# Schedule of the GpSimd split of the next batch's activations inside the attention loop

A Trainium2 kernel in raw Bass, reviewed for correctness before it was run.

## The reference

~~~python
import numpy as np
import jax
import jax.numpy as jnp
def _softmax(x, axis=-1):
    return jax.nn.softmax(x, axis=axis)
def _gelu(x):
    return jax.nn.gelu(x, approximate=True)
def _silu(x):
    return jax.nn.silu(x)
def _sigmoid(x):
    return jax.nn.sigmoid(x)
def _layernorm(x, axis=-1, eps=1e-05):
    m = jnp.mean(x, axis=axis, keepdims=True)
    v = jnp.var(x, axis=axis, keepdims=True)
    return (x - m) / jnp.sqrt(v + eps)
def _scatter_add(tgt, idx, src, axis=0):
    return tgt.at[idx].add(src)
def _segment_sum(src, seg, n):
    return jax.ops.segment_sum(src, seg, n)
kernel_name = 'mk_seq_postln_d1_jaxref_r2_fc9136'
def setup_inputs(seed: int=0):
    np.random.seed(seed)
    _w = jnp.asarray
    def _L0_attn_setup():
        import jax, jax.numpy as jnp
        import numpy as np
        import math
        D_MODEL = 512
        N_HEADS = 16
        D_HEAD = D_MODEL // N_HEADS
        LSR_RANK = 32
        B, T = (4, 1024)
        key = jax.random.key(seed)
        ks = jax.random.split(key, 11)
        s = 1.0 / math.sqrt(D_MODEL)
        x = jax.random.normal(ks[0], (B, T, D_MODEL), dtype=jnp.float32)
        Wq = jax.random.uniform(ks[1], (D_MODEL, D_MODEL), minval=-s, maxval=s)
        bq = jax.random.uniform(ks[2], (D_MODEL,), minval=-s, maxval=s)
        Wk = jax.random.uniform(ks[3], (D_MODEL, D_MODEL), minval=-s, maxval=s)
        bk = jax.random.uniform(ks[4], (D_MODEL,), minval=-s, maxval=s)
        Wv = jax.random.uniform(ks[5], (D_MODEL, D_MODEL), minval=-s, maxval=s)
        bv = jax.random.uniform(ks[6], (D_MODEL,), minval=-s, maxval=s)
        Wo = jax.random.uniform(ks[7], (D_MODEL, D_MODEL), minval=-s, maxval=s)
        bo = jax.random.uniform(ks[8], (D_MODEL,), minval=-s, maxval=s)
        Wq_lsr = jax.random.normal(ks[9], (N_HEADS, D_HEAD, LSR_RANK)) / math.sqrt(D_HEAD)
        Wk_lsr = jax.random.normal(ks[10], (N_HEADS, D_HEAD, LSR_RANK)) / math.sqrt(D_HEAD)
        return {'x': x, 'Wq': Wq, 'bq': bq, 'Wk': Wk, 'bk': bk, 'Wv': Wv, 'bv': bv, 'Wo': Wo, 'bo': bo, 'Wq_lsr': Wq_lsr, 'Wk_lsr': Wk_lsr}
    _L0_attn_in = _L0_attn_setup()
    def _L0_ffn_setup():
        import jax, jax.numpy as jnp
        import numpy as np
        import math
        B, L, D = (4, 2048, 512)
        F = 2048
        E = 16
        CAP_FACTOR = 1.0
        EPS = 1e-05
        key = jax.random.key(seed)
        ks = jax.random.split(key, 8)
        std = 0.02
        return {'x': jax.random.normal(ks[0], (B, L, D), dtype=jnp.float32), 'norm_weight': jnp.ones((D,), dtype=jnp.float32), 'router_weight': jax.random.normal(ks[1], (E, D), dtype=jnp.float32) * std, 'router_bias': jnp.zeros((E,), dtype=jnp.float32), 'fc1_weight': jax.random.normal(ks[2], (E, F, D), dtype=jnp.float32) * std, 'fc1_bias': jnp.zeros((E, F), dtype=jnp.float32), 'fc2_weight': jax.random.normal(ks[3], (E, D, F), dtype=jnp.float32) * std, 'fc2_bias': jnp.zeros((E, D), dtype=jnp.float32)}
    _L0_ffn_in = _L0_ffn_setup()
    _d = {'L0_attn_x': _L0_attn_in['x'], 'L0_attn_Wq': _L0_attn_in['Wq'], 'L0_attn_bq': _L0_attn_in['bq'], 'L0_attn_Wk': _L0_attn_in['Wk'], 'L0_attn_bk': _L0_attn_in['bk'], 'L0_attn_Wv': _L0_attn_in['Wv'], 'L0_attn_bv': _L0_attn_in['bv'], 'L0_attn_Wo': _L0_attn_in['Wo'], 'L0_attn_bo': _L0_attn_in['bo'], 'L0_attn_Wq_lsr': _L0_attn_in['Wq_lsr'], 'L0_attn_Wk_lsr': _L0_attn_in['Wk_lsr'], 'L0_ffn_norm_weight': _L0_ffn_in['norm_weight'], 'L0_ffn_router_weight': _L0_ffn_in['router_weight'], 'L0_ffn_router_bias': _L0_ffn_in['router_bias'], 'L0_ffn_fc1_weight': _L0_ffn_in['fc1_weight'], 'L0_ffn_fc1_bias': _L0_ffn_in['fc1_bias'], 'L0_ffn_fc2_weight': _L0_ffn_in['fc2_weight'], 'L0_ffn_fc2_bias': _L0_ffn_in['fc2_bias']}
    _x0 = _d['L0_attn_x']
    _d['L0_attn_x'] = jax.random.normal(jax.random.fold_in(jax.random.key(seed), 1), (8, 1024, 512), dtype=_x0.dtype)
    del _x0
    return _d
def reference(L0_attn_x, L0_attn_Wq, L0_attn_bq, L0_attn_Wk, L0_attn_bk, L0_attn_Wv, L0_attn_bv, L0_attn_Wo, L0_attn_bo, L0_attn_Wq_lsr, L0_attn_Wk_lsr, L0_ffn_norm_weight, L0_ffn_router_weight, L0_ffn_router_bias, L0_ffn_fc1_weight, L0_ffn_fc1_bias, L0_ffn_fc2_weight, L0_ffn_fc2_bias):
    def _L0_attn_ref(x, Wq, bq, Wk, bk, Wv, bv, Wo, bo, Wq_lsr, Wk_lsr):
        import jax, jax.numpy as jnp
        import numpy as np
        import math
        D_MODEL = 512
        N_HEADS = 16
        D_HEAD = D_MODEL // N_HEADS
        LSR_RANK = 32
        B, T = (4, 1024)
        Bq, Tq, _ = x.shape
        def split_heads(y):
            return y.reshape(Bq, Tq, N_HEADS, D_HEAD).transpose(0, 2, 1, 3)
        q = split_heads(x @ Wq.T + bq)
        k = split_heads(x @ Wk.T + bk)
        v = split_heads(x @ Wv.T + bv)
        q_lr = jnp.einsum('bhtd,hdr->bhtr', q, Wq_lsr)
        k_lr = jnp.einsum('bhtd,hdr->bhtr', k, Wk_lsr)
        scale = 1.0 / math.sqrt(max(LSR_RANK, 1))
        scores = jnp.einsum('bhir,bhjr->bhij', q_lr, k_lr) * scale
        causal_mask = jnp.triu(jnp.ones((Tq, Tq), dtype=bool), k=1)
        scores = jnp.where(causal_mask, jnp.float32(-jnp.inf), scores)
        attn = jax.nn.softmax(scores, axis=-1)
        y = jnp.einsum('bhij,bhjd->bhid', attn, v)
        y = y.transpose(0, 2, 1, 3).reshape(Bq, Tq, D_MODEL)
        return y @ Wo.T + bo
    def _L0_ffn_ref(x, norm_weight, router_weight, router_bias, fc1_weight, fc1_bias, fc2_weight, fc2_bias):
        import jax, jax.numpy as jnp
        import numpy as np
        import math
        B, L, D = (4, 2048, 512)
        F = 2048
        E = 16
        CAP_FACTOR = 1.0
        EPS = 1e-05
        b, l, d = x.shape
        n_tokens = b * l
        n_experts = router_weight.shape[0]
        capacity = max(1, math.ceil(CAP_FACTOR * n_tokens / n_experts))
        top_k = min(capacity, n_tokens)
        xf = x.reshape(n_tokens, d)
        rms = jnp.sqrt(jnp.mean(xf * xf, axis=-1, keepdims=True) + EPS)
        xn = xf / rms * norm_weight
        logits = xn @ router_weight.T + router_bias
        probs = jax.nn.softmax(logits, axis=-1)
        _, idx = jax.lax.top_k(logits.T, top_k)
        xe = xn[idx]
        h = jnp.einsum('ecd,efd->ecf', xe, fc1_weight) + fc1_bias[:, None, :]
        h = jax.nn.gelu(h, approximate=False)
        y = jnp.einsum('ecf,edf->ecd', h, fc2_weight) + fc2_bias[:, None, :]
        gates = jnp.take_along_axis(probs.T, idx, axis=1)
        flat_idx = idx.reshape(-1)
        contrib = (y * gates[:, :, None]).reshape(-1, d)
        output = jnp.zeros((n_tokens, d), dtype=x.dtype).at[flat_idx].add(contrib)
        gate_sums = jnp.zeros((n_tokens, 1), dtype=x.dtype).at[flat_idx].add(gates.reshape(-1, 1))
        assigned = gate_sums > 0
        output = jnp.where(assigned, output / jnp.where(assigned, gate_sums, 1.0), output)
        return output.reshape(b, l, d)
    x = L0_attn_x
    x = _layernorm(x + _L0_attn_ref(x, L0_attn_Wq, L0_attn_bq, L0_attn_Wk, L0_attn_bk, L0_attn_Wv, L0_attn_bv, L0_attn_Wo, L0_attn_bo, L0_attn_Wq_lsr, L0_attn_Wk_lsr), axis=-1)
    x = _layernorm(x + _L0_ffn_ref(x, L0_ffn_norm_weight, L0_ffn_router_weight, L0_ffn_router_bias, L0_ffn_fc1_weight, L0_ffn_fc1_bias, L0_ffn_fc2_weight, L0_ffn_fc2_bias), axis=-1)
    return x
_drawn_inputs = setup_inputs
def setup_inputs(seed=0):
    import zlib
    import numpy as np
    out = dict(_drawn_inputs(seed))
    spreads = {'L0_ffn_norm_weight': (1.0, 0.2),
     'L0_ffn_router_bias': (0.0, 0.8),
     'L0_ffn_fc1_bias': (0.0, 0.1),
     'L0_ffn_fc2_bias': (0.0, 0.1)}
    factors = {'L0_attn_bq': 34.506, 'L0_attn_bk': 64.0, 'L0_attn_bv': 3.304}
    for name, (base, spread) in spreads.items():
        noise = np.random.default_rng([zlib.crc32(name.encode()), seed]).standard_normal(out[name].shape)
        drawn = base * np.exp(spread * noise) if base else spread * noise
        out[name] = jnp.asarray(drawn.astype(out[name].dtype))
    for name, factor in factors.items():
        out[name] = (out[name] * factor).astype(out[name].dtype)
    return out
~~~

## The kernel before

This version passed the check below.

Parts that the change does not touch are left out, as marked.

~~~python
from contextlib import ExitStack
import numpy as np
import concourse.bass as bass
from concourse import mybir
F32 = mybir.dt.float32
F32R = mybir.dt.float32r
BF16 = mybir.dt.bfloat16
I32 = mybir.dt.int32
U32 = mybir.dt.uint32
ALU = mybir.AluOpType
ACT = mybir.ActivationFunctionType
AX = mybir.AxisListType
P = 128
D = 512
DC = D // P
HEADS = 16
DH = 32
HG = P // DH
GROUPS = HEADS // HG
T = 1024
TT = T // P
HALF = 512
EPS = 1e-5
SCALE = 1.0 / float(np.sqrt(DH))
MASKED = -(2.0 ** 120)
HI, LO = 0, 1
Q_STRIPS = (HI, LO, HI)
K_STRIPS = (HI, HI, LO)
MAX_STRIP = 96
# ... lines 30 to 34 left out
def build_weights(nc, w, scratch, keep):
    with ExitStack() as ctx:
        sb = lambda name, shape, dt=F32: ctx.enter_context(nc.sbuf_tensor(name, shape, dt))
        sem = lambda name: ctx.enter_context(nc.semaphore(name))
# ... lines 39 to 51 left out
        ps_fold = ctx.enter_context(nc.psum_tensor("ps_fold", [P, GROUPS, P], F32))
        ps_wq = ctx.enter_context(nc.psum_tensor("ps_wq", [P, GROUPS, DC * P], F32))
        ps_bias = ctx.enter_context(nc.psum_tensor("ps_bias", [P, HALF], F32))
        ps_bo = ctx.enter_context(nc.psum_tensor("ps_bo", [P, D], F32))
# ... lines 56 to 59 left out
        block = ctx.enter_context(nc.Block())
        @block.sync
        def _(sp):
            sp.wait_ge(zeroed, 2)
            for r in range(HG):
                rows = slice(DH * r, DH * r + DH)
                for blocks, name in ((lq, "LqT"), (lk, "LkT")):
                    sp.dma_start(blocks[rows, :, rows], w[name].rearrange("(g r) a b -> r a g b", r=HG)[r]
                                 ).then_inc(blocks_in, 16)
            sp.dma_start(wq[:], w["Wq"].rearrange("(g p) d -> p g d", p=P)).then_inc(in_q, 16)
            sp.dma_start(wk[:], w["WkT"].rearrange("(c p) (g n) -> p c g n", p=P, n=P)).then_inc(wk_in, 16)
            sp.dma_start(wv[:], w["WvT"].rearrange("(c p) n -> p c n", p=P)).then_inc(wv_in, 16)
            with nc.allow_non_contiguous_dma(reason="small bias columns"):
                sp.dma_start(bq[:], w["bq"].rearrange("(g p) -> p g", p=P)).then_inc(in_q, 16)
                sp.dma_start(bv[:], w["bv"].rearrange("(g p) -> p g", p=P)).then_inc(in_rest, 16)
                sp.dma_start(keep["bk"][:], w["bk"].rearrange("(g p) -> p g", p=P)).then_inc(in_rest, 16)
            sp.dma_start(keep["wo"][:], w["WoT"].rearrange("(c p) n -> p c n", p=P)).then_inc(in_rest, 16)
            sp.dma_start(bo[:], w["bo"].rearrange("(a n) -> a n", a=1).to_broadcast([P, D])).then_inc(in_rest, 16)
            sp.wait_ge(split_hi, 2)
            sp.wait_ge(split_lo, 2)
            sp.dma_start(scratch["wqk"].rearrange("g p k -> p g k"),
                         raw(parts[:]).rearrange("p g k c n -> p g (k c n)")).then_inc(stored, 16)
            sp.wait_ge(stored, 16)
        @block.gpsimd
        def _(pool):
            pool.memset(lq[:], 0.0).then_inc(zeroed, 1)
            pool.memset(lk[:], 0.0).then_inc(zeroed, 1)
        @block.tensor
        def _(pe):
            pe.wait_ge(blocks_in, 16 * 2 * HG)
            for g in range(GROUPS):
                mm = pe.matmul(ps_fold[:, g, :], lq[:, g, :], lk[:, g, :], start=True, stop=True)
            mm.then_inc(fold_mm, 1)
            pe.wait_ge(folded, 1)
            pe.wait_ge(in_q, 32)
            for g in range(GROUPS):
                for c in range(DC):
                    mm = pe.matmul(ps_wq[:, g, c * P:(c + 1) * P], wq[:, g, c * P:(c + 1) * P], fold[:, g, :],
                                   start=True, stop=True)
                mm.then_inc(wq_mm, 1)
            for g in range(GROUPS):
                mm = pe.matmul(ps_bias[:, g:g + 1], fold[:, g, :], bq[:, g:g + 1], start=True, stop=True)
            mm.then_inc(bias_done, 1)
            pe.wait_ge(wide, 2)
            pe.wait_ge(in_rest, 64)
            for c in range(DC):
                mm = pe.matmul(ps_bo[:], bv_wide[:, c, :], keep["wo"][:, c, :], start=(c == 0), stop=(c == DC - 1))
            mm.then_inc(bo_mm, 1)
        @block.vector
        def _(dve):
            dve.memset(ones[:], 1.0).then_inc(wide, 1)
            dve.wait_ge(fold_mm, 1)
            dve.tensor_copy(fold[:], ps_fold[:]).then_inc(folded, 1)
            dve.wait_ge(wk_in, 16)
            dve.tensor_copy(parts[:, :, 2], wk[:].rearrange("p c g n -> p g c n")).then_inc(split_hi, 1)
            for g in range(GROUPS):
                dve.wait_ge(wq_mm, g + 1)
                dve.tensor_copy(wqf[:, g], ps_wq[:, g, :].rearrange("p (c n) -> p c n", c=DC)).then_inc(copied, 1)
            dve.wait_ge(copied, GROUPS)
            dve.tensor_copy(parts[:, :, 0], wqf[:]).then_inc(split_hi, 1)
            dve.wait_ge(split_hi, 2)
            for g in range(GROUPS):
                dve.tensor_tensor(parts[:, g, 1], wqf[:, g], raw(parts[:, g, 0]), ALU.subtract)
                ins = dve.tensor_tensor(parts[:, g, 3], wk[:, :, g, :], raw(parts[:, g, 2]), ALU.subtract)
            ins.then_inc(split_lo, 2)
            dve.wait_ge(bias_done, 1)
            dve.tensor_copy(keep["bq"][:], ps_bias[:, 0:GROUPS]).then_inc(copied, 1)
            dve.wait_ge(in_rest, 64)
            for g in range(GROUPS):
                ins = dve.tensor_scalar(bv_wide[:, g, :], ones[:], bv[:, g:g + 1], None, ALU.mult)
            ins.then_inc(wide, 1)
            dve.wait_ge(v_hi, 1)
            dve.tensor_tensor(keep["wv"][:, LO], wv[:], raw(keep["wv"][:, HI]), ALU.subtract).then_inc(split_lo, 1)
            dve.wait_ge(bo_mm, 1)
            dve.tensor_tensor(keep["bo"][:], ps_bo[:], bo[:], ALU.add).then_inc(split_lo, 1)
        @block.scalar
        def _(act):
            act.wait_ge(wv_in, 16)
            act.activation(keep["wv"][:, HI], wv[:], ACT.Copy).then_inc(v_hi, 1)
def plan_batch():
    order = [("v", t) for t in range(TT)]
    for g in range(GROUPS):
        order += plan_step(g, True)
    order += [("out", t) for t in range(TT)]
    e = len(attend_steps())
    for g in range(GROUPS):
        n = order.index(("values", g, e - 1))
        order[n:n + 3] = [order[n + 2], order[n], order[n + 1]]
    return order
def attend_steps():
    return [(hh, j, max(0, j * P - hh * HALF)) for hh in range(2) for j in range(4 * hh + 4)]
def max_steps():
    out = []
    for h in range(HG):
        out += [(h, it, it, 0, (it + 1) * P) for it in range(4)]
        out += [(h, it, it, 0, HALF) for it in range(4, TT)]
        out += [(h, it + 4, it, HALF, (it + 1) * P - HALF) for it in range(4, TT)]
    return out
PROB_BUFS = 4
DEN_PIECES = 4
LEAD = 3
TAIL = 4
def attend_parts(g, k, e):
    parts = [("scores", g, k, 0), ("scores", g, k, 1)]
    for n in ([k - 1] if k > 0 else []) + ([k] if k == e - 1 else []):
        parts += [("values", g, n), ("sums", g, n)]
    return parts
def plan_step(g, attend):
    order = [("proj", g, i) for i in range(4)]
    e, m = len(attend_steps()) if attend else 0, len(max_steps())
    if not attend:
        return order + [("max", g, i) for i in range(m)] + [("maxT", g)]
    parts = [part for k in range(e) for part in attend_parts(g, k, e)]
    first, final = parts.index(("scores", g, LEAD, 0)), len(parts) - TAIL
    done = 0
    for n, part in enumerate(parts):
        order.append(part)
        if first <= n < final and part[0] != "values":
            share = m * (n + 1 - first) // (final - first)
            order += [("max", g, i) for i in range(done, share)]
            done = share
        if n == len(parts) - 3:
            order.append(("maxT", g))
    assert done == m
    return order
def build_attention(nc, x_dram, xT_dram, x1_dram, scratch, keep, NB):
    with ExitStack() as ctx:
        sb = lambda name, shape, dt=F32: ctx.enter_context(nc.sbuf_tensor(name, shape, dt))
        ps = lambda name, shape, dt=F32: ctx.enter_context(nc.psum_tensor(name, shape, dt))
        sem = lambda name: ctx.enter_context(nc.semaphore(name))
        xs = sb("x_parts", [P, 2, DC, T], F32R)
        wqk = sb("wqk_group", [P, 4, DC, P], F32R)
        nat = sb("natural", [P, 4, T])
        q_ops = sb("q_operands", [P, 2, HG, T], F32R)
        k_ops = sb("k_operands", [P, 2, HG, T], F32R)
        v = sb("v_rows", [P, TT, D])
        y = sb("y_cols", [P, GROUPS, T])
        probs = sb("probs", [P, PROB_BUFS, 2, HALF])
        mx = sb("max_slots", [P, HG, 12])
        mrow = sb("row_max", [P, HG, TT])
        mneg = sb("minus_max", [HG * TT, 2, P], F32R)
        den = sb("denominators", [P, HALF])
        xres = sb("x_residual", [P, 2, D])
        x1 = sb("x1_tile", [P, 2, D])
        stats = sb("ln_stats", [P, TT, 6])
        mv = sb("ln_mv", [P, 2, 2])
        std = sb("ln_std", [P, 2])
        rstd = sb("ln_rstd", [P, 2])
        eps = sb("eps_tile", [P, 1])
        ones = sb("ones_f32", [P, DH])
        ident = sb("ident_f32", [P, P])
        identb = sb("ident_bf16", [P, P], BF16)
        mask_q = sb("mask_q_rows", [P, P], BF16)
        shared = ps("shared_banks", [P, 2, HALF])
        st = ps("scores_t", [P, 2, 2, HALF])
        yb = ps("y_bank", [P, HALF])
        db = ps("den_bank", [P, HALF])
        bank_full = [sem(f"bank{k}_full") for k in range(2)]
        bank_free = [sem(f"bank{k}_free") for k in range(2)]
        consts, strip_zero, strips_filled, own_zeros, ident_ready = sem("consts"), sem("strip_zero"), sem("strips_filled"), sem("own_zeros"), sem("ident_ready")
        x_in, x_split, w_in = sem("x_in"), sem("x_split"), sem("w_in")
        hi_ready, first_hi = sem("hi_ready"), sem("first_hi")
        sp_passed, pool_passed, dve_passed = sem("sp_passed"), sem("pool_passed"), sem("dve_passed")
        strips_sent = [sem(f"strips_sent{h}") for h in range(HG)]
        st_full, exp_done, pv_done, normed = sem("st_full"), sem("exp_done"), sem("pv_done"), sem("normed")
        masked = sem("masked")
        y_drained, den_drained, rden_ready = sem("y_drained"), sem("den_drained"), sem("rden_ready")
        mx_joined, mneg_hi, m_sent = sem("mx_joined"), sem("mneg_hi"), sem("m_sent")
        res_in, x1_out = [sem(f"res_in{r}") for r in range(2)], [sem(f"x1_out{r}") for r in range(2)]
        bo_added, summed, stats_ready, mv_ready, std_ready, rstd_ready, x1_ready = (
            sem("bo_added"), sem("summed"), sem("stats_ready"), sem("mv_ready"), sem("std_ready"),
            sem("rstd_ready"), sem("x1_ready"))
        N_CONSTS = 5
        STRIPS = 16 * 2 * len(Q_STRIPS)
        steps, maxes = attend_steps(), max_steps()
        NE, NM = len(steps), len(maxes)
        batch = plan_batch()
        lead_in = plan_step(GROUPS - 1, False)
        uses_bank = lambda item: item[0] not in ("scores", "values", "sums")
        N_LEAD = sum(map(uses_bank, lead_in))
        N_BATCH = sum(map(uses_bank, batch))
        N_LAST = N_BATCH - 4 - NM - 1
        assert N_BATCH % 2 == 0
        def slot_of(k, pair):
            return (2 * k + pair) % PROB_BUFS
        assert PROB_BUFS == 4 and (2 * NE) % PROB_BUFS == 0
        diagonal = [j * P >= hh * HALF for hh, j, _ in steps]
        N_DIAG = 2 * sum(diagonal)
        def masked_through(k):
            return 2 * sum(diagonal[:k + 1])
        def ends_half(item):
            return item[0] == "sums" and steps[item[2]][1] == 4 * steps[item[2]][0] + 3
        def pieces_at(item, left):
            if ends_half(item):
                return left
            if left == 0 or not uses_bank(item):
                return 0
            if item[0] == "out":
                return left if item[1] in (0, 2) else 1
            return 1 if item[0] != "max" or item[2] % 2 == 0 else 0
        SPLIT_FROM = NE - DC
        def turns(order, base):
            at, n = {}, base
            for item in order:
                if uses_bank(item):
                    at[item] = (n % 2, n // 2)
                    n += 1
            return at
        lead_turns = turns(lead_in, 0)
        batch_turns = turns(batch, N_LEAD)
        last = [i for i in batch if not (i[0] in ("proj", "max", "maxT") and i[1] == GROUPS - 1)]
        last_turns = turns(last, N_LEAD)
        def scope(b, lead=False):
            if lead:
                return lead_in, lead_turns, 0
            if isinstance(b, int) and b == NB - 1:
                return last, last_turns, b * (N_BATCH // 2)
            return batch, batch_turns, b * (N_BATCH // 2)
        def await_parts(eng, passed, b, g, lead=False):
            _, at, off = scope(b, lead)
            for i in (2, 3):
                bank, turn = at[("proj", g, i)]
                plain(eng, bank_free[bank], off + turn + 1, passed)
        def each_batch(eng, run):
            if NB > 1:
                with eng.Fori(0, NB - 1) as b:
                    run(b)
            run(NB - 1)
        block = ctx.enter_context(nc.Block())
        @block.sync
        def _(sp):
            def load_x(b, n):
                for h in range(HG):
                    sp.wait_ge(strips_sent[h], n * STRIPS)
                sp.dma_start(nat[:], xT_dram.rearrange("(c p) t -> p c t", p=P)[:, :, bass.ds(b * T, T)]
                             ).then_inc(x_in, 16)
            def load_w(g):
                sp.dma_start(raw(wqk[:]), scratch["wqk"][g].rearrange("p (k c n) -> p k c n", k=4, c=DC)).then_inc(w_in, 16)
            def strips(b, g, lead=False):
                await_parts(sp, sp_passed, b, (g - 1) % GROUPS, lead)
                for h in range(HG):
                    src = slice(DH * h, DH * h + DH)
                    for s in range(3):
                        dst = slice(DH * s, DH * s + DH)
                        sp.dma_start(raw(q_ops[dst, g % 2, h, :]), nat[src, Q_STRIPS[s], :]).then_inc(strips_sent[h], 16)
                        sp.dma_start(raw(k_ops[dst, g % 2, h, :]), nat[src, 2 + K_STRIPS[s], :]).then_inc(strips_sent[h], 16)
            def run(b):
                n0 = b * GROUPS
                more = not (isinstance(b, int) and b == NB - 1)
                for g in range(GROUPS - 1):
                    load_w(g + 1)
                    strips(b, g + 1)
                if more:
                    load_x(b + 1, n0 + GROUPS)
                    load_w(0)
                    strips(b, 0)
                for t in range(TT):
                    sp.wait_ge(summed, b * TT + max(t - 1, 0))
                    sp.dma_start(xres[:, t % 2], x_dram[bass.ds(b * T + t * P, P), :]).then_inc(res_in[t % 2], 16)
                    if t >= 2:
                        store(b, t - 2)
                store(b, TT - 2)
                store(b, TT - 1)
            def store(b, t):
                sp.wait_ge(x1_ready, b * TT + t + 1)
                sp.dma_start(x1_dram[bass.ds(b * T + t * P, P), :], x1[:, t % 2]).then_inc(x1_out[t % 2], 16)
            load_x(0, 0)
            load_w(0)
            strips(0, 0, True)
            each_batch(sp, run)
            for r in range(2):
                sp.wait_ge(x1_out[r], 16 * TT // 2 * NB)
        @block.gpsimd
        def _(pool):
            pool.memset(eps[:], EPS).then_inc(consts, 1)
            pool.memset(ones[:], 1.0).then_inc(consts, 1)
            pool.memset(ident[:], 0.0).then_inc(own_zeros, 1)
            pool.memset(mask_q[:], 0.0).then_inc(own_zeros, 1)
            pool.wait_ge(own_zeros, 2)
            pool.affine_select(out=ident[:], in_=ident[:], compare_op=ALU.not_equal, fill=1.0, base=0,
                               pattern=[[-1, P]], channel_multiplier=1).then_inc(ident_ready, 1)
            pool.wait_ge(ident_ready, 1)
            pool.tensor_copy(identb[:], ident[:]).then_inc(consts, 2)
            pool.affine_select(out=mask_q[:], in_=mask_q[:], compare_op=ALU.is_ge, fill=MASKED, base=0,
                               pattern=[[-1, P]], channel_multiplier=1).then_inc(consts, 1)
            def split_x(n, piece):
                c = piece % DC
                if piece == 0:
                    await_parts(pool, pool_passed, n - 1, GROUPS - 2)
                    plain(pool, x_in, 16 * (n + 1), pool_passed)
                if piece < DC:
                    ins = pool.tensor_copy(xs[:, HI, c, :], nat[:, c, :])
                else:
                    if piece == DC:
                        pool.wait_ge(x_split, 2 * n + 1)
                    ins = pool.tensor_tensor(xs[:, LO, c, :], nat[:, c, :], raw(xs[:, HI, c, :]), ALU.subtract)
                if c == DC - 1:
                    ins.then_inc(x_split, 1)
            def mask_probs(b, g, k, pair):
                c0 = steps[k][2]
                s = (b * GROUPS + g) * NE + k
                block = probs[:, slot_of(k, pair), :, c0:c0 + P]
                plain(pool, exp_done, 2 * s + pair + 3, pool_passed)
                pool.affine_select(out=block, in_=block, compare_op=ALU.is_ge, fill=0.0, base=0,
                                   pattern=[[0, 2], [1, P]], channel_multiplier=-1).then_inc(masked, 1)
            def normalise(b, g, hh):
                n = 2 * (b * GROUPS + g) + hh
                half = y[:, g, hh * HALF:(hh + 1) * HALF]
                plain(pool, y_drained, n + 1, pool_passed)
                pool.wait_ge(rden_ready, DEN_PIECES * (n + 1))
                pool.tensor_tensor(half, half, den[:], ALU.mult).then_inc(normed, 1)
            def run(b):
                order, _, _ = scope(b)
                more = not (isinstance(b, int) and b == NB - 1)
                left, half = 0, None
                for item in order:
                    left -= pieces_at(item, left)
                    if half is not None and left == 0:
                        normalise(b, *half)
                        half = None
                    if ends_half(item):
                        half, left = (item[1], steps[item[2]][0]), DEN_PIECES - 1
                    if item[0] == "scores" and diagonal[item[2]]:
                        mask_probs(b, *item[1:])
                    if more and item[0] == "values" and item[1] == GROUPS - 2 and item[2] >= SPLIT_FROM:
                        for piece in range(2):
                            split_x(b + 1, 2 * (item[2] - SPLIT_FROM) + piece)
                    if item[0] != "out":
                        continue
                    t = item[1]
                    pool.wait_ge(res_in[t % 2], 16 * (b * (TT // 2) + t // 2 + 1))
                    pool.tensor_tensor(xres[:, t % 2], xres[:, t % 2], keep["bo"][:], ALU.add).then_inc(bo_added, 1)
            pool.memset(den[:], 0.0).then_inc(normed, 1)
            pool.wait_ge(normed, 1)
            pool.memset(raw(k_ops[MAX_STRIP:P]), 0.0).then_inc(strip_zero, 1)
            pool.wait_ge(strip_zero, 1)
            pool.memset(raw(k_ops[MAX_STRIP:MAX_STRIP + 2]), 1.0).then_inc(strips_filled, 1)
            pool.wait_ge(strips_filled, 1)
            pool.memset(raw(q_ops[MAX_STRIP:P]), 0.0).then_inc(strips_filled, 1)
            pool.wait_ge(strips_filled, 2)
            each_batch(pool, run)
        @block.tensor
        def _(pe):
            def take(bank, turn, off):
                pe.wait_ge(bank_free[bank], off + turn)
            def run(b, lead=False):
                order, at, off = scope(b, lead)
                nxt = 0 if lead else b * GROUPS + 1
                for item in order:
                    kind = item[0]
                    if kind == "scores":
                        scores(b, *item[1:])
                        continue
                    if kind == "values":
                        values(b, *item[1:])
                        continue
                    if kind == "sums":
                        if steps[item[2]][1] == 0:
                            pe.wait_ge(den_drained, 2 * (b * GROUPS + item[1]) + steps[item[2]][0])
                        weigh(item[2], db, lambda h, j: ones[:]).then_inc(pv_done, 1)
                        continue
                    bank, turn = at[item]
                    out = shared[:, bank, :]
                    if kind == "maxT":
                        pe.wait_ge(mx_joined, 2 if lead else 2 * (nxt + item[1] + 1))
                    take(bank, turn, off)
                    if kind == "v":
                        t = item[1]
                        if t == 0:
                            pe.wait_ge(x_split, 2 * (b + 1))
                        mm = product(out, [(xs[:, a, c, t * P:(t + 1) * P], keep["wv"][:, w, c, :])
                                           for a, w in ((HI, HI), (LO, HI), (HI, LO)) for c in range(DC)])
                        mm.then_inc(bank_full[bank], 1)
                    elif kind == "proj":
                        g, i = item[1], item[2]
                        if i == 0:
                            pe.wait_ge(w_in, 16 * (1 if lead else nxt + g + 1))
                            if lead:
                                pe.wait_ge(x_split, 2)
                            elif g == GROUPS - 1:
                                pe.wait_ge(x_split, 2 * (b + 2))
                        which, hh = i // 2, i % 2
                        mm = product(out, [(wqk[:, 2 * which + w, c, :], xs[:, a, c, hh * HALF:(hh + 1) * HALF])
                                           for a, w in ((HI, HI), (LO, HI), (HI, LO)) for c in range(DC)])
                        mm.then_inc(bank_full[bank], 1)
                    elif kind == "max":
                        g, (h, _, it, k0, n) = item[1], maxes[item[2]]
                        if item[2] % 12 == 0:
                            pe.wait_ge(strips_sent[h], (1 if lead else nxt + g + 1) * STRIPS)
                        buf = (g + 1) % 2
                        diag = k0 + n == (it + 1) * P
                        mm = pe.matmul(out[:, 0:n], q_ops[0:MAX_STRIP, buf, h, it * P:(it + 1) * P],
                                       k_ops[0:MAX_STRIP, buf, h, k0:k0 + n], start=True, stop=not diag)
                        if diag:
                            mm = pe.matmul(out[:, n - P:n], identb[:], mask_q[:], start=False, stop=True)
                        mm.then_inc(bank_full[bank], 1)
                    elif kind == "maxT":
                        pe.transpose(out[0:HG * TT, 0:P], mrow[:].rearrange("p h t -> p (h t)"), ident[:]
                                     ).then_inc(bank_full[bank], 1)
                    elif kind == "out":
                        t = item[1]
# ... lines 461 to 468 left out
            def scores(b, g, k, pair):
                hh, j, c0 = steps[k]
                buf = g % 2
                s = (b * GROUPS + g) * NE + k
                if k == 0 and pair == 0:
                    pe.wait_ge(m_sent, 32 * (b * GROUPS + g + 1))
# ... lines 475 to 480 left out
            def values(b, g, k):
                hh, j, c0 = steps[k]
                s = (b * GROUPS + g) * NE + k
                if g == 0 and k == 0:
                    _, at, off = scope(b)
# ... lines 486 to 506 left out
        def _(act):
# ... lines 508 to 556 left out
            def drain(b, g, hh, k):
                act.wait_ge(pv_done, (b * GROUPS + g) * NE + k + 2)
                act.activation(y[:, g, hh * HALF:(hh + 1) * HALF], yb[:], ACT.Copy).then_inc(y_drained, 1)
            def exps(b, g, k, pair):
                c0 = steps[k][2]
                s = (b * GROUPS + g) * NE + k
                act.wait_ge(st_full, 2 * s + pair + 1)
                if pair == 0:
# ... lines 565 to 576 left out
        def _(dve):
            def run(b, lead=False):
                order, at, off = scope(b, lead)
                pieces = []
                for item in order:
# ... lines 582 to 584 left out
                    if ends_half(item):
                        n = 2 * (b * GROUPS + item[1]) + steps[item[2]][0]
                        dve.wait_ge(pv_done, (b * GROUPS + item[1]) * NE + item[2] + 2)
                        dve.wait_ge(normed, n + 1)
                        dve.tensor_copy(den[:], db[:]).then_inc(den_drained, 1)
# ... lines 590 to 657 left out
E_N = 16
F_N = 2048
FC = F_N // P
TABLE = D + E_N
QT = HALF // P
BLK = 4
NBLK = FC // BLK
def build_router(nc, x1_dram, w, table, logits_dram, logits, NB):
    with ExitStack() as ctx:
        sb = lambda name, shape, dt=F32: ctx.enter_context(nc.sbuf_tensor(name, shape, dt))
        ps = lambda name, shape, dt=F32: ctx.enter_context(nc.psum_tensor(name, shape, dt))
        sem = lambda name: ctx.enter_context(nc.semaphore(name))
# ... lines 670 to 818 left out
def build_selection(nc, table, logits_dram, list_dram, logits, NB):
    N = NB * T
    CAP = N // E_N
    ROWS = E_N * NB
    NCH = N // P
    LO_N = 32
    HI_N = max(CAP // LO_N, 1)
    with ExitStack() as ctx:
        sb = lambda name, shape, dt=F32: ctx.enter_context(nc.sbuf_tensor(name, shape, dt))
        ps = lambda name, shape, dt=F32: ctx.enter_context(nc.psum_tensor(name, shape, dt))
        sem = lambda name: ctx.enter_context(nc.semaphore(name))
# ... lines 830 to 895 left out
        BITS = 31
        SEARCHES = 1 + (BITS - 1) // 2
# ... lines 898 to 999 left out
        def _(dve):
# ... lines 1001 to 1038 left out
            PER = 6
# ... lines 1040 to 1101 left out
def build_experts(nc, w, table, list_dram, x1_dram, NB):
    N = NB * T
    CAP = N // E_N
    CT = CAP // P
    with ExitStack() as ctx:
        sb = lambda name, shape, dt=F32: ctx.enter_context(nc.sbuf_tensor(name, shape, dt))
        ps = lambda name, shape, dt=F32: ctx.enter_context(nc.psum_tensor(name, shape, dt))
        sem = lambda name: ctx.enter_context(nc.semaphore(name))
# ... lines 1110 to 1144 left out
        TURN_AT = {6: (0, 1), 9: (2, 3)}
        PIECES = 4
# ... lines 1147 to 1304 left out
        def _(pe):
# ... lines 1306 to 1314 left out
            THREE = ((HI, HI), (LO, HI), (HI, LO))
# ... lines 1316 to 1360 left out
def build_final(nc, x1_dram, out_dram, NB):
    UNITS = NB * T // HALF
    with ExitStack() as ctx:
        sb = lambda name, shape, dt=F32: ctx.enter_context(nc.sbuf_tensor(name, shape, dt))
        sem = lambda name: ctx.enter_context(nc.semaphore(name))
# ... lines 1366 to 1425 left out
def build_program(nc, x, xT, w, out, NB):
    N = NB * T
    scratch = {"wqk": nc.dram_tensor("scratch_wqk", [GROUPS, P, 4 * DC * P], F32).ap()}
    x1_dram = nc.dram_tensor("scratch_x1", [N, D], F32).ap()
    table = nc.dram_tensor("scratch_table", [N, TABLE], F32).ap()
    logits_dram = nc.dram_tensor("scratch_logits", [E_N, N], F32).ap()
    list_dram = nc.dram_tensor("scratch_lists", [E_N, N // E_N], U32).ap()
    with ExitStack() as ctx:
        sb = lambda name, shape, dt=F32: ctx.enter_context(nc.sbuf_tensor(name, shape, dt))
# ... lines 1435 to 1438 left out
    with ExitStack() as ctx:
        logits = ctx.enter_context(nc.sbuf_tensor("logits_t", [E_N, N], F32))
# ... lines 1441 to 1444 left out
def kernel(**inputs):
# ... lines 1446 to 1449 left out
    B, S, _ = attn("x").shape
# ... lines 1451 to 1462 left out
    w = {k: nc.dram_tensor("in_" + k, arrays["in_" + k].shape, mybir.dt.from_np(arrays["in_" + k].dtype),
                           kind="ExternalInput").ap() for k in layout}
    out = nc.dram_tensor("out_x", (B * S, D), F32, kind="ExternalOutput").ap()
# ... lines 1466 to 1469 left out
~~~

## The change

While attention runs on one batch, the next batch's transposed x is loaded into `nat`, and GpSimd splits it into high and low float32r parts in `xs`. This version starts the split at key step `DC` of the second-to-last head group instead of at the last four steps. The split should then be ready well before the tensor engine projects the next batch's first group. The `x_split` semaphore hands the finished parts over.

~~~diff
--- before.py
+++ after.py
@@ -256,9 +256,9 @@
                 return 0
             if item[0] == "out":
                 return left if item[1] in (0, 2) else 1
             return 1 if item[0] != "max" or item[2] % 2 == 0 else 0
-        SPLIT_FROM = NE - DC
+        SPLIT_FROM = DC
         def turns(order, base):
             at, n = {}, base
             for item in order:
                 if uses_bank(item):
~~~

## The check

The check is the build for the chip, then a run in the instruction-level simulator with its race detector on. The run must end, and the outputs must be finite and agree with the reference within bounds. The ways it can end:

A. it passes
B. a data race: two accesses to the same memory (SBUF, PSUM or DRAM) that nothing orders, a PSUM bank conflict among them
C. a semaphore race: a wait that different increments can meet, or an increment or clear that is not ordered with a wait and can change what the wait sees
D. deadlock or hang: instructions wait on each other for ever, whether the build finds the cycle, the simulator stops, or the run times out
E. NaN or inf turns up in an output or on the way
F. wrong values: finite, but they differ from the reference by more than the check allows
G. a read of memory that was never written or still holds another tile's data, or an access out of bounds
H. the build refuses the kernel: no space, an operand or instruction that the hardware rules do not allow, or a check of the builder such as low-precision accumulation
I. the chip stops the program with an error

## The review, before the run

The only edit is `SPLIT_FROM = DC`. `attend_steps()` gives 4 + 8 steps, so NE = 12 and DC = 4. The value moves from 8 to 4.

**Piece count (least trust).** The visible consumer is GpSimd's `run`: `item[1] == GROUPS - 2 and item[2] >= SPLIT_FROM`, followed by `for piece in range(2): split_x(b + 1, 2 * (item[2] - SPLIT_FROM) + piece)`.
- Before: steps 8..11 gave pieces 0..7, which are four HI copies and four LO subtractions.
- Now: steps 4..11 give pieces 0..15. The start moved, but nothing bounds the end, and `range(2)` was not reduced to one piece per step.

In `split_x`, `c = piece % DC` keeps the index legal. Pieces 8..15 take the `else` branch, so they rewrite `xs[:, LO, c, :]` twice more. `if c == DC - 1: ins.then_inc(x_split, 1)` now fires at pieces 3, 7, 11 and 15. That is four increments per batch where every wait assumes two.

**`xs` against TensorE, b = 0.** The lead-in leaves `x_split` at 2.
- Piece 3 (step 5) makes it 3, and piece 7 (step 7) makes it 4.
- PE's `pe.wait_ge(x_split, 2 * (b + 2))` at `("proj", 3, 0)` needs 4, so it orders PE only behind piece 7.
- GpSimd still has LO writes 8..15 to do at steps 8..11.
- `plan_batch` moves `("proj", 3, 0)` ahead of `("values", 2, 11)`, while pieces 14 and 15 sit at that values item.
- PE's product reads `xs[:, LO]` at every `c` through the `(LO, HI)` pair. Nothing orders pieces 14 and 15 with those reads.
- The `masked` handshake cannot cover them, because the last mask for group 2 is issued before pieces 12..15.

The rewritten values may be the same bytes, but the accesses are unordered.

**`xs` on GpSimd itself.** Piece 8 rewrites what piece 4 wrote, with no wait on the completion of piece 4. This file uses own-engine semaphores for such pairs elsewhere, for example `strip_zero`. The Trainium skill's GPSIMD Engine Reference says consecutive Pool instructions are no barrier between cores. Each core keeps its own partitions here, so this is a weaker complaint than the PE one.

**`nat`.** The late pieces still read `nat[:, c, :]`. The projections of group 3 are drained into `nat`, and the strip DMAs read them there. The drain follows PE, and PE was released at piece 7. So late reads of `nat` also race with the drain and could subtract from projection data.

**Later trips.** After b = 0 the count is 6. In b = 1, PE's wait is for 6 and is already met, so it may read `xs` before any of the new split. GpSimd's own `pool.wait_ge(x_split, 2 * n + 1)` with n = 2 needs 5 and is also stale. The drift grows by 2 per trip. Wrong values would follow if nothing stopped the run sooner.

**Does the code run?** x has 8 batches of 1024, so NB = 8 and `more` holds for seven loop trips.

**Checked and found safe.**
- First overwrite of `xs`: piece 0 still waits through `await_parts(pool, pool_passed, n - 1, GROUPS - 2)`, so group 2's projections have finished reading it.
- x arrival: `plain(pool, x_in, 16 * (n + 1), pool_passed)` is still ahead of piece 0.
- Deadlock: the earlier `x_in` wait needs the group 2 projections, `strips(b, 3)` and `load_x`. None of these needs GpSimd past step 4. Surplus increments cannot block a `wait_ge`.
- Semaphore order: all surplus increments come from one engine in order, so each threshold is met by one definite increment. It is simply the wrong one.
- Build: no shape, dtype or allocation changes, and no assert covers the piece count.
- Uninitialised reads: `xs` and `nat` are fully written by then, so NaN is unlikely.

The fault that shows first should be the unordered GpSimd write of `xs` LO in the first trip.

Chances: A 3%, B 88%, C 3%, D 2%, E 0.5%, F 2.5%, G 0.5%, H 0.5%, I 0%.

Forecast: B.

## The result

The version failed with a data race.

~~~text
RaceCondition: Single-core race (core 0)
WRITE(x_parts) without proper synchronization with prior op WRITE(x_parts) which is Pool instruction #69, but this WRITE is only synchronized with Pool instructions through #68.
Prior Instruction I-966 :  PL TensorTensor wait:S[x_split]>=R[Pool_tmp_963] out=[dt.float32r@x_parts_set+4096:[[8192, 128], [1, 1024]]] in=[dt.float32@natural_set:[[4096, 128], [1, 1024]], dt.float32@x_parts_set:[[8192, 128], [1, 1024]]] op=AluOpType.subtract 
Current Instruction I-998 :  PL TensorTensor out=[dt.float32r@x_parts_set+4096:[[8192, 128], [1, 1024]]] in=[dt.float32@natural_set:[[4096, 128], [1, 1024]], dt.float32@x_parts_set:[[8192, 128], [1, 1024]]] op=AluOpType.subtract 
~~~

## The repair

A later version passed the same check. Against the failing version:

~~~diff
--- before.py
+++ after.py
@@ -375,19 +375,19 @@
                 for item in order:
                     left -= pieces_at(item, left)
                     if half is not None and left == 0:
                         normalise(b, *half)
                         half = None
                     if ends_half(item):
                         half, left = (item[1], steps[item[2]][0]), DEN_PIECES - 1
                     if item[0] == "scores" and diagonal[item[2]]:
                         mask_probs(b, *item[1:])
-                    if more and item[0] == "values" and item[1] == GROUPS - 2 and item[2] >= SPLIT_FROM:
+                    if more and item[0] == "values" and item[1] == GROUPS - 2 and 0 <= item[2] - SPLIT_FROM < DC:
                         for piece in range(2):
                             split_x(b + 1, 2 * (item[2] - SPLIT_FROM) + piece)
                     if item[0] != "out":
                         continue
                     t = item[1]
                     pool.wait_ge(res_in[t % 2], 16 * (b * (TT // 2) + t // 2 + 1))
                     pool.tensor_tensor(xres[:, t % 2], xres[:, t % 2], keep["bo"][:], ALU.add).then_inc(bo_added, 1)
             pool.memset(den[:], 0.0).then_inc(normed, 1)
             pool.wait_ge(normed, 1)
~~~

## Why

**The fault.** The line that changed is `SPLIT_FROM = DC`, which moves the start from 8 to 4. The line that breaks is the consumer: `if more and item[0] == "values" and item[1] == GROUPS - 2 and item[2] >= SPLIT_FROM:`. It has a lower bound only. With `NE` = 12 the old start left exactly four steps, 8 to 11. At two pieces per step, that gave the eight pieces `split_x` is written for. A start at 4 leaves eight steps, and `2 * (item[2] - SPLIT_FROM) + piece` runs from 0 to 15.

`split_x` has no notion of a ninth piece. It takes `c = piece % DC`, and every piece from `DC` up goes to the subtraction branch. So pieces 4, 8 and 12 all write `xs[:, LO, 0, :]`.

**How the message arises.** `xs` is `[P, 2, DC, T]`, so `LO` starts 4 × 1024 = 4096 elements into a row. Both instructions write `x_parts_set+4096` over 1024 elements, which is `xs[:, LO, 0, :]`.

- I-966 carries `wait:S[x_split]>=R[Pool_tmp_963]`. Only `piece == DC` has that wait, so I-966 is piece 4, at `("values", 2, 6)`.
- I-998 makes the same write with no wait. The next piece with c = 0 is piece 8, at `("values", 2, 8)`.

The numbers #68 and #69 fit this as well. Between values step 5 (pieces 2 and 3) and values step 6 the visible Pool code issues no other compute instruction. Steps 4 to 7 are not diagonal, so they have no masks. The `normalise` of the first half is already done before values step 4. So piece 3 directly precedes piece 4. Its `x_split` increment is what piece 4 waits for, and this gives Pool knowledge of itself through #68, piece 3.

Piece 4 itself increments nothing, because only `c == DC - 1` does. Piece 7 does increment `x_split`, but Pool waits for nothing from it before piece 8. The mask waits in between evidently bring no newer knowledge of Pool. The write of piece 8 is therefore unordered with the write of piece 4, and the checker stops there.

**What else the surplus would do (not run).** Four increments of `x_split` per trip instead of two make every later wait stale. Pieces 14 and 15 also fall after PE's `("proj", 3, 0)` in the plan, with nothing ordering them against PE's reads. The run stopped before any of this could show.

**The repair.** One line: the test becomes `0 <= item[2] - SPLIT_FROM < DC`. The split then covers steps 4 to 7 and pieces 0 to 7, with two increments of `x_split` per batch. Piece 8 no longer exists, so the reported pair is gone. The stale counts and the late pieces go with it.

This cures the fault; it does not silence the check, since no wait was added to satisfy the checker. `SPLIT_FROM = DC` stays in the passing version, so the check accepts the early start itself.

**Not settled.** The message does not name the loop trip. If the Pool number counts issued instructions, it must be the first, because one trip issues 64 masks on top of the eleven set-up instructions in `build_attention`. The body of `plain` is left out above, so the exact Pool count cannot be checked. PE's `values` is left out too, so what the mask waits tell Pool about itself is known from the message alone.

## On a chip

The reported pair alone would probably do little: by the skill's GPSIMD page each Q7 core keeps its own 16 partitions and takes its instructions in turn, and piece 8 repeats piece 4's subtraction. The surplus pieces could still do harm, since the last of them may rewrite `xs` under PE's reads, or subtract from `nat` after new projections have landed there. That rests on the code and was not run.

## The review in hindsight

The review chose the right letter. The step that decided it was counting pieces: "Now: steps 4..11 give pieces 0..15", followed through `c = piece % DC` to the repeated writes of `xs[:, LO, c, :]`.

The ranking was off. It named the very pair the tool reported, "Piece 8 rewrites what piece 4 wrote, with no wait on the completion of piece 4", but called it "a weaker complaint than the PE one". Chip behaviour was allowed to set the order there. The check reports the first unordered pair it meets. Piece 8 sits at values step 8, well before `("proj", 3, 0)`, which `plan_batch` puts just ahead of values step 11. Placing the two in plan order would have shown which comes first.

One claim goes too far: in later trips PE "may read `xs` before any of the new split". The masks for steps 9 and 10 follow pieces 0 to 7 in the Pool stream, and PE's values of those steps come before `("proj", 3, 0)`. If PE's `values` waits on `masked`, as the review itself supposed for the first trip, PE is already behind those pieces whatever `x_split` says. That wait is in lines left out above, so the claim should have been conditional.

## What to carry to other kernels

When a change moves the start of a work window, check what ends it: a test with only a lower bound grows when its start moves earlier, and a start written as total minus count may have been hiding the upper bound. Count the pieces, and the semaphore increments, that the new window yields. A modulo on the index keeps surplus pieces in bounds, so they show up as repeated writes rather than as an index error. A second write by the same GpSimd engine to the same bytes also needs an ordering edge for the race detector here.
